# A change to a kernel

A Trainium2 kernel in Tile. Each change is traced through the code before it is run; then its result is given, and at the end why.

## The reference

~~~python
import numpy as np
import jax
import jax.numpy as jnp
def _softmax(x, axis=-1):
    return jax.nn.softmax(x, axis=axis)
def _gelu(x):
    return jax.nn.gelu(x, approximate=True)
def _silu(x):
    return jax.nn.silu(x)
def _sigmoid(x):
    return jax.nn.sigmoid(x)
def _layernorm(x, axis=-1, eps=1e-5):
    m = jnp.mean(x, axis=axis, keepdims=True)
    v = jnp.var(x, axis=axis, keepdims=True)
    return (x - m) / jnp.sqrt(v + eps)
def _scatter_add(tgt, idx, src, axis=0):
    return tgt.at[idx].add(src)
def _segment_sum(src, seg, n):
    return jax.ops.segment_sum(src, seg, n)
kernel_name = 'mk_rec_standalone_d1_rec_9f20fc'
def setup_inputs(seed: int = 0):
    np.random.seed(seed)
    _w = jnp.asarray
    def _rec_inputs():
        import jax
        import jax.numpy as jnp
        _rk = jax.random.key(seed)
        r_sparse_embedding = -9.29491e-06 + 0.100016 * jax.random.normal(jax.random.fold_in(_rk, 1), (1024, 39, 64), jnp.float32)
        return r_sparse_embedding
    r_sparse_embedding = _rec_inputs()
    def _L0_rec_setup():
        import jax, jax.numpy as jnp
        import numpy as np
        B, F, E = (2048, 39, 64)
        HID = [64, 64, 64]
        def _cin_layer(Xk, X0, W, b):
            O = W.shape[0]
            Hk, Fdim = (Xk.shape[1], X0.shape[1])
            Wr = W.reshape(O, Hk, Fdim)
            return jnp.einsum('bhe,bfe,ohf->boe', Xk, X0, Wr) + b[None, :, None]
        key = jax.random.key(seed)
        ks = jax.random.split(key, 10)
        x = jax.random.normal(ks[0], (B, F, E), dtype=jnp.float32) * 0.1
        in0, in12 = (F * F, F * HID[0])
        W0 = jax.random.normal(ks[1], (HID[0], in0), dtype=jnp.float32) * 0.02
        b0 = jnp.zeros((HID[0],), dtype=jnp.float32)
        W1 = jax.random.normal(ks[2], (HID[1], in12), dtype=jnp.float32) * 0.02
        b1 = jnp.zeros((HID[1],), dtype=jnp.float32)
        W2 = jax.random.normal(ks[3], (HID[2], in12), dtype=jnp.float32) * 0.02
        b2 = jnp.zeros((HID[2],), dtype=jnp.float32)
        fc_w = jax.random.normal(ks[4], (1, sum(HID)), dtype=jnp.float32) * 0.05
        fc_b = jnp.zeros((1,), dtype=jnp.float32)
        return {'sparse_embedding': x, 'W0': W0, 'b0': b0, 'W1': W1, 'b1': b1, 'W2': W2, 'b2': b2, 'fc_w': fc_w, 'fc_b': fc_b}
    _L0_rec_all = _L0_rec_setup()
    _L0_rec_in = {k: v for k, v in _L0_rec_all.items() if k in ('W0', 'b0', 'W1', 'b1', 'W2', 'b2', 'fc_w', 'fc_b', )}
    del _L0_rec_all
    return {
        "r_sparse_embedding": r_sparse_embedding,
        "L0_rec_W0": _L0_rec_in["W0"],
        "L0_rec_b0": _L0_rec_in["b0"],
        "L0_rec_W1": _L0_rec_in["W1"],
        "L0_rec_b1": _L0_rec_in["b1"],
        "L0_rec_W2": _L0_rec_in["W2"],
        "L0_rec_b2": _L0_rec_in["b2"],
        "L0_rec_fc_w": _L0_rec_in["fc_w"],
        "L0_rec_fc_b": _L0_rec_in["fc_b"],
    }
def reference(r_sparse_embedding, L0_rec_W0, L0_rec_b0, L0_rec_W1, L0_rec_b1, L0_rec_W2, L0_rec_b2, L0_rec_fc_w, L0_rec_fc_b):
    import jax
    import jax.numpy as jnp
    def _L0_rec_ref(sparse_embedding, W0, b0, W1, b1, W2, b2, fc_w, fc_b):
        import jax, jax.numpy as jnp
        import numpy as np
        B, F, E = (2048, 39, 64)
        HID = [64, 64, 64]
        def _cin_layer(Xk, X0, W, b):
            O = W.shape[0]
            Hk, Fdim = (Xk.shape[1], X0.shape[1])
            Wr = W.reshape(O, Hk, Fdim)
            return jnp.einsum('bhe,bfe,ohf->boe', Xk, X0, Wr) + b[None, :, None]
        X0 = sparse_embedding
        Xk = X0
        outs = []
        for W, b in ((W0, b0), (W1, b1), (W2, b2)):
            Xk = _cin_layer(Xk, X0, W, b)
            outs.append(Xk.sum(axis=-1))
        cin_output = jnp.concatenate(outs, axis=-1)
        return cin_output @ fc_w.T + fc_b
    y = _L0_rec_ref(r_sparse_embedding, L0_rec_W0, L0_rec_b0, L0_rec_W1, L0_rec_b1, L0_rec_W2, L0_rec_b2, L0_rec_fc_w, L0_rec_fc_b)
    return y
~~~

## The kernel

This version passes the check below.

~~~python
from contextlib import ExitStack
import concourse.bass as bass
import concourse.tile as tile
from concourse import mybir
from concourse._compat import with_exitstack
F32 = mybir.dt.float32
I32 = mybir.dt.int32
AF = mybir.ActivationFunctionType
ALU = mybir.AluOpType
AX = mybir.AxisListType
B, F, E, H = 1024, 39, 64, 64
FH = F * H
FT = F + 1
NG = 3
K = NG * F
NX = 128 - K
NT = 5
STEP = (0, 2, 2, 3, 1)
BASE = (0, 35, 11, 1, 17)
OFFSET = (0, 1, 3, 2, -1)
ONLY = 9
PAIRS = ((0, 1), (0, 2), (3, 1), (3, 2), (0, 4), (3, 4))
NPAIR = len(PAIRS)
SQUARE = 32
NCHUNK = NPAIR + 2
MM = 512
SUB = 1024
BLK = 2048
NA = 10
NQ = NA // 2
NW = 3
NF = F // NW
BB = BLK // E
SB = SUB // E
NBLK = B // BB
NTAB = 3
NY = 3
YB = B // 4
U_STEPS = ((10, -29), (20, -8), (23, -2), (25, -36), (28, 32))
V_STEPS = ((0, -3), (20, 6), (25, 33), (28, -35), (31, -39))
def label(i, row):
    if row < K:
        return (row % F + BASE[i] + STEP[i] * (row // F)) % F
    e = row - K
    if i == NT - 1 and e < ONLY:
        return F
    return 3 * e + (e >= ONLY) + (e > ONLY) + OFFSET[i]
def small_labels(r):
    u = 4 + r + 2 * min(r, 23) + sum(by for at, by in U_STEPS if r >= at)
    return u, u + sum(by for at, by in V_STEPS if r >= at)
def split(labels, taken):
    rows = []
    for row, ab in enumerate(labels):
        key = tuple(sorted(ab))
        if key not in taken:
            taken.add(key)
            rows.append((row, *ab))
    runs = []
    while rows:
        n = 1
        if len(rows) > 1:
            by = [y - x for x, y in zip(rows[0], rows[1])]
            kind = (rows[0][1] == rows[0][2], rows[0][2] == F)
            while (
                n < len(rows)
                and by[0] == 1
                and by[1] > 0
                and by[2] == (0 if kind[1] else by[1])
                and [y - x for x, y in zip(rows[n - 1], rows[n])] == by
                and (rows[n][1] == rows[n][2], rows[n][2] == F) == kind
            ):
                n += 1
        row, p, q = rows[0]
        runs.append((row, n, p, q, by[1] if n > 1 else 1, by[2] if n > 1 else 1))
        rows = rows[n:]
    return runs
_taken = set()
RUNS = [
    split([(label(i, row), label(k, row)) for row in range(128)], _taken) for i, k in PAIRS
]
RUNS.append(split([small_labels(r) for r in range(SQUARE)], _taken))
RUNS.append(split([(small_labels(r)[0], F) for r in range(SQUARE)], _taken))
assert _taken == {(a, b) for a in range(F) for b in range(a, FT)}
assert max(2 * s + b for s, b in zip(STEP, BASE)) <= F
@with_exitstack
def cin_kernel(ctx: ExitStack, tc: tile.TileContext, x, w0t, b0, w1, b1, w2, b2, fc_w, fc_b, out):
    nc = tc.nc
    PSUM = bass.MemoryType.PSUM
    DRAM = bass.MemoryType.DRAM
    const = ctx.enter_context(tc.tile_pool(name="const", bufs=1))
    dram = ctx.enter_context(tc.tile_pool(name="dram", bufs=1, space=DRAM))
    prods = ctx.enter_context(tc.tile_pool(name="prods", bufs=4))
    psum = ctx.enter_context(tc.tile_pool(name="psum", bufs=8, space=PSUM))
    ctx.enter_context(tc.manual_schedule())
    xv = x.rearrange("b f e -> f b e")
    xd = [dram.tile([2 * FT, BLK], F32, name=f"xd{k}") for k in range(NTAB)]
    xh = [dram.tile([F, SUB], F32, name=f"xh{k}") for k in range(2)]
    def bank(name):
        return psum.tile([128, MM], F32, name=name, tag="po")
    def load(n, engine=nc.sync):
        first = n % 2 * FT
        engine.dma_start(
            xd[n // 2 % NTAB][first : first + F].rearrange("f (b e) -> f b e", e=E),
            xv[:, n * BB : (n + 1) * BB, :],
        )
    def gather_rows(dst, table, k):
        nc.gpsimd.indirect_dma_start(
            dst, None, table, bass.IndirectOffsetOnAxis(ap=lists[:, k : k + 1], axis=0)
        )
    def roll(n, tiles=range(NT)):
        for i in tiles:
            k = n % 2 * NT + i
            gather_rows(rt[n % 2][:, i], xd[n // 2 % NTAB][: FT if k < NT else 2 * FT], k)
    def roll_small(n):
        table = xd[n // 2 % NTAB].rearrange("f (t c) -> (f t) c", c=SUB)
        for k, dst in enumerate((ut, vt)):
            gather_rows(dst[n // 2 % 2], table, 2 * NT + k)
    wa = const.tile([128, NCHUNK, 3 * H], F32, name="wa")
    columns = const.tile([128, 3], F32, name="columns")
    v2 = const.tile([128, 128], F32, name="v2")
    v2v = v2.rearrange("p (low s b) -> p low s b", s=2, b=32)
    twice = const.tile([128, H, 2], F32, name="twice")
    b2s = const.tile([H, 1], F32, name="b2s")
    b1s = const.tile([128, 1], F32, name="b1s")
    b0s = const.tile([128, 1], F32, name="b0s")
    fc0s = columns[:, 1:2]
    fcb = const.tile([NY * 32, 1], F32, name="fcb")
    wfin = const.tile([H + F, 1], F32, name="wfin")
    kfin = const.tile([NY * 32, 1], F32, name="kfin")
    lists = const.tile([128, 2 * NT + 2], I32, name="lists")
    rt = [const.tile([128, NT, BLK], F32, name=f"r{k}") for k in range(2)]
    ut = [const.tile([128, SUB], F32, name=f"u{k}") for k in range(2)]
    vt = [const.tile([128, SUB], F32, name=f"v{k}") for k in range(2)]
    ones = const.tile([16, 2, 128], F32, name="ones")
    ones1 = const.tile([16, 2, 128], F32, name="ones1")
    ones0 = const.tile([16, 2, 128], F32, name="ones0")
    both = const.tile([128, F * FT], F32, name="both")
    pairs = const.tile([128, NCHUNK, 128], F32, name="pairs")
    unit = const.tile([128, 128], F32, name="unit")
    def product(n, c, cols=slice(0, BLK), p=None):
        if p is None:
            p = prods.tile([128, BLK], F32, name="p", tag="p")
        if c < NPAIR:
            i, k = PAIRS[c]
            r = rt[n % 2]
            nc.vector.tensor_tensor(p[:, cols], r[:, i, cols], r[:, k, cols], ALU.mult)
        else:
            nc.vector.tensor_tensor(p[:, 0:SUB], ut[n // 2 % 2], vt[n // 2 % 2], ALU.mult)
        return p
    prep = tc.tile_pool(name="prep", bufs=1)
    with prep as prep:
        w2s = prep.tile([128, FH // 2], F32, name="w2s")
        w1s = prep.tile([128, FH // 2], F32, name="w1s")
        w0s = prep.tile([NW * F, NF * H], F32, name="w0s")
        flat = prep.tile([128, 4, NA, 32], F32, name="flat")
        fcrow = prep.tile([1, 3 * H], F32, name="fcrow")
        fcrow2 = prep.tile([1, 2, H, 2], F32, name="fcrow2")
        fc2 = prep.tile([128, H], F32, name="fc2")
        warm = prep.tile([1, 1], F32, name="warm")
        place = prep.tile([128, 1], I32, name="place")
        apart = prep.tile([128, 128], I32, name="apart")
        shifts = prep.tile([128, 3, NT], F32, name="shifts")
        steps_at = prep.tile([128, 2, 5], F32, name="steps_at")
        steps_by = prep.tile([128, 2, 5], F32, name="steps_by")
        lane = prep.tile([128, 1], I32, name="lane")
        parity = prep.tile([128, 2], I32, name="parity")
        mask = prep.tile([128, 2], F32, name="mask")
        nc.vector.memset(ones, 1.0)
        nc.vector.memset(fc2, 0.0)
        nc.vector.memset(v2, 0.0)
        nc.vector.memset(warm, 0.0)
        nc.vector.memset(wfin[0:H], 1.0)
        nc.sync.dma_start(fcrow, fc_w)
        def load_half(k):
            nc.scalar.dma_start(
                xh[k].rearrange("f (b e) -> b f e", e=E), x[k * SB : (k + 1) * SB]
            )
        nc.scalar.dma_start(w2s, w2.rearrange("o (s n) -> (o s) n", s=2))
        load_half(0)
        nc.scalar.dma_start(w0s, w0t.rearrange("b (s a) h -> (b s) (a h)", s=NW))
        nc.scalar.dma_start(w1s, w1.rearrange("o (s n) -> (o s) n", s=2))
        load_half(1)
        nc.gpsimd.iota(place, pattern=[[0, 1]], base=0, channel_multiplier=1)
        nc.gpsimd.iota(apart, pattern=[[1, 128]], base=0, channel_multiplier=-1)
        nc.scalar.copy(warm, warm)
        nc.scalar.copy(
            pairs.rearrange("p c n -> p (c n)"),
            nc.const_aps.tensor(0.0, (128, NCHUNK * 128), F32),
        )
        pv = [bank("pv") for _ in range(2)]
        pt = [bank("pt") for _ in range(2)] + pv
        idle = bank("idle")
        pw = [bank("pw") for _ in range(2)]
        small = bank("small")
        def spin(n=1, cols=MM // 2):
            for _ in range(n):
                nc.tensor.matmul(
                    idle[:, 0:cols],
                    nc.const_aps.tensor(1.0, (128, 128), F32),
                    nc.const_aps.tensor(1.0, (128, cols), F32),
                    start=True,
                    stop=True,
                )
        spin()
        tmp = prep.tile([128, 16], F32, name="tmp")
        wide = prep.tile([128, 5, NT], F32, name="wide")
        fields_of = prep.tile([128, NT], F32, name="fields_of")
        used = [0]
        def new():
            used[0] += 1
            return tmp[:, used[0] - 1 : used[0]]
        def step(x, at, by, out=None):
            out = new() if out is None else out
            nc.vector.tensor_scalar(out, x, at, by, ALU.is_ge, ALU.mult)
            return out
        def fused(out, x, scalar, y, op0, op1):
            nc.vector.scalar_tensor_tensor(out, x, scalar, y, op0, op1)
        row, j, f0, late, v, extra = (new() for _ in range(6))
        nc.vector.tensor_scalar(parity[:, 1:2], place, 1, None, ALU.bitwise_and)
        nc.gpsimd.tensor_copy(mask[:, 1:2], parity[:, 1:2])
        nc.gpsimd.tensor_scalar(mask[:, 0:1], mask[:, 1:2], -1.0, 1.0, ALU.mult, ALU.add)
        for i in range(NT):
            at = OFFSET[i] - 3 * K + (0 if i < NT - 1 else -F)
            for k, by in enumerate((STEP[i], BASE[i], at)):
                nc.gpsimd.memset(shifts[:, k, i : i + 1], float(by))
        one = ones[0:1, 0, 0:1]
        def double(dst, src):
            for s in range(2):
                nc.gpsimd.tensor_copy(dst[:, :, s], src)
        def turn(dst, row):
            nc.tensor.matmul(dst, row, one, start=True, stop=True)
        def turn_row(h, at, row, k):
            turn(small[h : h + H, at : at + 1], row[:, k * H : k * H + H])
        def turn_twice(at, row, k):
            turn(small[:, at : at + 1], row[:, k].rearrange("p h s -> p (h s)"))
        double(fcrow2[:, 1], fcrow[:, 2 * H : 3 * H])
        double(fcrow2[:, 0], fcrow[:, H : 2 * H])
        for k, series in enumerate((U_STEPS, V_STEPS)):
            for i, (at, by) in enumerate(series):
                nc.gpsimd.memset(steps_at[:, k, i : i + 1], float(at))
                nc.gpsimd.memset(steps_by[:, k, i : i + 1], float(by))
        bothv = both.rearrange("p (a b) -> p a b", b=FT)
        nc.gpsimd.memset(bothv[0:H, :, F], 0.0)
        for h in (0, H):
            turn_row(h, 1, fcrow, 0)
        for at, k in ((0, 1), (6, 0)):
            turn_twice(at, fcrow2, k)
        turn_row(0, 2, fcrow, 2)
        spin(1, MM // 4)
        nc.vector.tensor_copy(row, place)
        step(row, F, 1.0, j)
        step(row, K + ONLY, 1.0, late)
        fused(j, row, 2.0 * F, j, ALU.is_ge, ALU.add)
        fused(v, row, float(K + ONLY + 1), late, ALU.is_ge, ALU.add)
        step(row, K, 1.0, extra)
        fused(f0, j, -float(F), row, ALU.mult, ALU.add)
        fused(v, row, 3.0, v, ALU.mult, ALU.add)
        nc.vector.tensor_scalar(wide[:, 0], shifts[:, 1], f0, None, ALU.add)
        nc.vector.tensor_scalar(wide[:, 3], shifts[:, 2], v, None, ALU.add)
        fused(wide[:, 1], shifts[:, 0], j, wide[:, 0], ALU.mult, ALU.add)
        nc.vector.tensor_scalar(
            wide[:, 3, NT - 1 : NT], wide[:, 3, NT - 1 : NT], late, float(F), ALU.mult, ALU.add
        )
        nc.vector.tensor_scalar(fc2[:, 0::32], mask, small[:, 0:1], None, ALU.mult)
        step(wide[:, 1], F, -float(F), wide[:, 2])
        nc.vector.tensor_tensor(wide[:, 1], wide[:, 1], wide[:, 2], ALU.add)
        nc.vector.tensor_tensor(wide[:, 4], wide[:, 3], wide[:, 1], ALU.subtract)
        fused(fields_of, wide[:, 4], extra, wide[:, 1], ALU.mult, ALU.add)
        nc.vector.tensor_copy(lists[:, 0:NT], fields_of)
        nc.vector.tensor_scalar(lists[:, NT : 2 * NT], fields_of, float(FT), None, ALU.add)
        def fill_ones(k, engine, src):
            engine.dma_start(xd[k][F::FT].rearrange("r (p c) -> p r c", c=128), src)
        nc.vector.tensor_scalar(unit, apart, 0, None, ALU.is_equal)
        for h in (0, H):
            rows = slice(h, h + H)
            nc.vector.tensor_copy(
                twice[rows], unit[rows, rows].unsqueeze(2).to_broadcast([H, H, 2])
            )
        r, most, seat, far = (new() for _ in range(4))
        both_of = prep.tile([128, 2], F32, name="both_of")
        jumps = prep.tile([128, 2], F32, name="jumps")
        nc.vector.tensor_scalar(lane, place, SQUARE - 1, None, ALU.bitwise_and)
        nc.vector.tensor_copy(r, lane)
        step(row, 32.0, 1.0, seat)
        nc.vector.tensor_scalar(steps_at, steps_at, r, None, ALU.is_le)
        nc.vector.tensor_scalar(most, r, 23.0, 2.0, ALU.min, ALU.mult)
        halves = [slice(0, SUB), slice(SUB, BLK)]
        for k, cols in enumerate(halves):
            for i in range(4):
                gather_rows(rt[0][:, i, cols], xh[k], i)
        load(1, nc.gpsimd)
        blocks = prep.tile([128, 2, 320], F32, name="blocks")
        w2v = w2s.rearrange("p (h f) -> p h f", f=F)
        for k in range(2):
            for u in range(2):
                f0 = u * 19 + k * 10
                nc.tensor.matmul(
                    pv[k][H * u : H * u + H, 0:320],
                    fc2,
                    w2v[:, :, f0 : f0 + 10],
                    start=True,
                    stop=True,
                )
        spin()
        def turn_w0(k):
            n = min(128, NF * H - k * 128)
            nc.tensor.transpose(
                pw[k // 4][0:n, k % 4 * NW * F : (k % 4 + 1) * NW * F],
                w0s[:, k * 128 : k * 128 + n],
                unit[0 : NW * F, 0 : NW * F],
            )
        for k in range(2):
            nc.vector.transpose(
                blocks[:, k].rearrange("p (f h) -> p f h", h=32),
                pv[k][:, 0:320].rearrange("p (h f) -> p f h", f=10),
            )
        nc.vector.tensor_tensor(steps_at, steps_at, steps_by, ALU.mult)
        fused(seat, row, 96.0, seat, ALU.is_ge, ALU.add)
        step(row, 64.0, 2.0 * FT - 1.0, far)
        nc.vector.tensor_reduce(jumps, steps_at, AX.X, ALU.add)
        fused(most, r, 4.0, most, ALU.add, ALU.add)
        column = blocks.rearrange("h k (f j) -> h (k f) j", j=32)[:, :, 0]
        def spread_v2(u, lo, n):
            rows = slice(H * u, H * u + H)
            nc.tensor.matmul(
                pv[u][:, 0:n],
                twice[rows].rearrange("p h s -> p (h s)"),
                column[rows, lo : lo + n],
                start=True,
                stop=True,
            )
        spread_v2(0, 0, 20)
        spread_v2(1, 1, 19)
        for k in range(7):
            turn_w0(k)
        for u, at, low, lo, n in ((0, 0, 1, 0, 20), (1, 0, 1, 20, 12), (1, 12, 0, 0, 7)):
            nc.vector.tensor_tensor(
                v2v[:, low, :, lo : lo + n],
                pv[u][:, at : at + n].unsqueeze(1).to_broadcast([128, 2, n]),
                mask.unsqueeze(2).to_broadcast([128, 2, n]),
                ALU.mult,
            )
        nc.vector.tensor_scalar(v2v[:, 0, :, F - 32], mask, small[:, 6:7], None, ALU.mult)
        both3 = both.rearrange("p (s a b) -> p s a b", s=NW, b=FT)
        for k, n in enumerate((8, 5)):
            for t in range(2):
                m = (n + 1 - t) // 2
                nc.scalar.copy(
                    both3[0:H, :, 8 * k + t : 8 * k + t + 2 * m - 1 : 2, 0:F],
                    pw[k][H * t : H * t + H, 0 : m * NW * F].rearrange(
                        "h (a b s) -> h s a b", b=F, s=NW
                    ),
                )
        nc.vector.tensor_tensor(seat, seat, far, ALU.add)
        nc.vector.tensor_tensor(both_of[:, 0:1], most, jumps[:, 0:1], ALU.add)
        nc.vector.tensor_tensor(both_of[:, 1:2], both_of[:, 0:1], jumps[:, 1:2], ALU.add)
        nc.vector.tensor_scalar(lists[:, 2 * NT :], both_of, 2.0, seat, ALU.mult, ALU.add)
        w1v = w1s.rearrange("o (h f) -> o h f", f=F)
        groups = [(k, min(NA * k, F - NA)) for k in range(4)]
        for k, a in groups:
            nc.tensor.matmul(
                pt[k][:, 0 : 32 * NA],
                v2,
                w1v[:, :, a : a + NA],
                start=True,
                stop=True,
            )
        for k, a in groups:
            nc.vector.transpose(
                flat[:, k], pt[k][:, 0 : 32 * NA].rearrange("p (h f) -> p f h", f=NA)
            )
        for k, a in groups:
            new = NA * k - a
            rows = slice(NA * k, a + NA)
            copy = nc.scalar.copy if k < 3 else nc.vector.tensor_copy
            copy(bothv[H:128, rows, 0:32], flat[H:128, k, new:])
            if k > 1:
                first = slice(0, 3) if k == 2 else slice(k, k + 1)
                nc.scalar.copy(
                    bothv[H:128, NA * first.start : rows.stop, 32:FT].rearrange(
                        "h (k a) b -> h k a b", k=first.stop - first.start
                    ),
                    flat[0:H, first, new:, 0 : FT - 32],
                )
        first = [prods.tile([128, BLK], F32, name="p", tag="p") for _ in range(3)]
    def weight_rows(c):
        for at, n, a, b, sa, sb in RUNS[c]:
            out = pairs[:, c, at : at + n]
            def diagonal(p, q, sp, sq):
                at, by = p * FT + q, sp * FT + sq
                return both[:, at : at + by * (n - 1) + 1 : by]
            if b == F or a == b:
                nc.scalar.copy(out, diagonal(a, b, sa, sb))
            else:
                nc.vector.tensor_tensor(
                    out, diagonal(a, b, sa, sb), diagonal(b, a, sb, sa), ALU.add
                )
    def spread(c):
        for n in (SQUARE, 2 * SQUARE):
            nc.scalar.copy(pairs[:, c, n : 2 * n], pairs[:, c, 0:n])
    turned = []
    def weight_turn(c):
        place = len(turned) % 4 * 128
        if not place:
            tr = bank("tr")
        else:
            tr = turned[-1]
        turned.append(tr)
        nc.tensor.transpose(tr[:, place : place + 128], pairs[:, c], unit)
        nc.scalar.copy(wa[:, c, 0 : 2 * H], tr[:, place : place + 2 * H])
        nc.scalar.copy(wa[:, c, 2 * H :], tr[:, place : place + H])
    work = ctx.enter_context(tc.tile_pool(name="work", bufs=2))
    sums = const.tile([H + F, B], F32, name="sums")
    po, g = {}, {}
    def open_block(n):
        if n not in po:
            po[n] = [bank("po") for _ in range(BLK // MM)]
    def multiply(n, c, p, quarters=range(BLK // MM)):
        open_block(n)
        for m in quarters:
            side = m % 2 * H
            nc.tensor.matmul(
                po[n][m],
                wa[:, c, side : side + 2 * H],
                p[:, bass.ts(m, MM)],
                start=n % 2 == 0 and c == 0,
                stop=n % 2 == 1 and c == NPAIR - 1,
            )
    def join(n, p):
        open_block(n + 1)
        def tiles(t, side):
            rows = slice(SQUARE * t, SQUARE * t + SQUARE)
            return rows, po[n + t // 2][2 * t % 4 + side]
        for side in range(2):
            for t in range(4):
                for half in range(2):
                    rows, dst = tiles(t, side)
                    at = (side + half) * H
                    nc.tensor.matmul(
                        dst[half * H : half * H + H],
                        wa[rows, NPAIR, at : at + H],
                        p[rows, bass.ts(side, MM)],
                        start=t >= 2,
                        stop=t < 2 and half == side,
                    )
        for t in range(4):
            for side in range(2):
                rows, dst = tiles(t, side)
                half = (1 - side) * H
                nc.tensor.matmul(
                    dst[half : half + H],
                    wa[rows, NPAIR + 1, H : 2 * H],
                    ut[n // 2 % 2][rows, bass.ts(side, MM)],
                    start=False,
                    stop=t < 2,
                )
    def fields(n):
        g[n] = []
        for m in range(BLK // SUB):
            gt = work.tile([H + F, SUB], F32, name="g", tag="g")
            nc.scalar.copy(gt[H : H + F], rt[n % 2][0:F, 0, bass.ts(m, SUB)])
            g[n].append(gt)
    def finish_bank(n, m, z):
        one, other = slice(m % 2 * H, m % 2 * H + H), slice((m + 1) % 2 * H, (m + 1) % 2 * H + H)
        nc.scalar.activation(z[one], po[n][m][other], AF.Identity, bias=fc0s[other])
        at = bass.ts(m % 2, MM)
        return lambda: nc.vector.scalar_tensor_tensor(
            g[n][m // 2][0:H, at], po[n][m][one], b0s[one], z[one], ALU.add, ALU.mult
        )
    def finish(n):
        z = [work.tile([128, MM], F32, name="z", tag="z") for _ in range(BLK // SUB)]
        then = [finish_bank(n, m, z[m // 2]) for m in range(BLK // MM)]
        for m in range(BLK // MM):
            then[m]()
            if m % 2:
                b_at = n * BB + m // 2 * SB
                nc.vector.tensor_reduce(
                    sums[:, b_at : b_at + SB],
                    g[n][m // 2].rearrange("p (b e) -> p b e", e=E),
                    AX.X,
                    ALU.add,
                )
    def finish_quarter(n, m):
        z = work.tile([128, MM], F32, name="z", tag="z")
        finish_bank(n, m, z)()
        b_at = n * BB + m * MM // E
        nc.vector.tensor_reduce(
            sums[:, b_at : b_at + MM // E],
            g[n][m // 2][:, bass.ts(m % 2, MM)].rearrange("p (b e) -> p b e", e=E),
            AX.X,
            ALU.add,
        )
    def last_weights(pk):
        for low, at, n in ((1, 0, 32), (0, 32, F - 32)):
            nc.tensor.matmul(
                pk[at : at + n, 0:1], v2v[:, low, 0, 0:n], b1s, start=True, stop=True
            )
        fc1 = v2v[:, 0, 0, F - 32 : FT - 32]
        total = pk[0 : NY * 32, 1:2]
        nc.tensor.matmul(total, b1s.to_broadcast([128, NY * 32]), fc1, start=True, stop=False)
        nc.tensor.matmul(
            total, b2s.to_broadcast([H, NY * 32]), columns[0:H, 2:3], start=False, stop=True
        )
        nc.scalar.copy(wfin[H : H + F], pk[0:F, 0:1])
        nc.scalar.activation(kfin, total, AF.Identity, bias=fcb, scale=float(E))
    AHEAD = 4
    TAIL = 2
    steps = []
    for n in range(0, NBLK, 2):
        steps += [(n, c) for c in range(NPAIR + 1)] + [(n + 1, c) for c in range(NPAIR)]
    over = {at: n for at, (n, c) in enumerate(steps) if c == NPAIR - n % 2}
    p = {}
    for k, (n, c) in enumerate(steps[:3]):
        p[n, c] = first[k]
        if k != 1:
            weight_rows(c)
        if not k:
            weight_turn(c)
            spin()
        if k < 2:
            for m in range(2):
                product(n, c, slice(m * MM, (m + 1) * MM), p[n, c])
                if not k and not m:
                    weight_rows(steps[1][1])
        else:
            product(n, c, halves[0], p[n, c])
    nc.scalar.copy(columns[0:H, 1:3], small[0:H, 1:3])
    nc.scalar.copy(fc0s[H:128], small[H:128, 1:2])
    for n, c in steps[:3]:
        product(n, c, halves[1], p[n, c])
    n, c = steps[3]
    weight_rows(c)
    p[n, c] = product(n, c, halves[0])
    product(n, c, halves[1], p[n, c])
    def fill_table():
        nc.scalar.copy(ones0, ones)
        fill_ones(0, nc.sync, ones0)
        for k in (1, 0):
            nc.sync.dma_start(xd[0][0:F, halves[k]], xh[k])
        roll(0, (4,))
        roll_small(0)
        roll(1)
        for h in (0, H):
            nc.gpsimd.dma_start(b0s[h : h + H], b0.rearrange("(h o) -> h o", o=1))
        nc.gpsimd.dma_start(b1s, b1.rearrange("(h o) -> h o", o=1).to_broadcast([H, 2]))
        nc.gpsimd.dma_start(b2s, b2.rearrange("(h o) -> h o", o=1))
        nc.gpsimd.dma_start(
            fcb, fc_b.rearrange("(p o) -> p o", o=1).to_broadcast([NY * 32, 1])
        )
        fill_ones(2, nc.gpsimd, ones)
    for k, (n, c) in enumerate(steps[:3]):
        multiply(n, c, p[n, c], (0,))
        if k < 2:
            weight_turn(steps[k + 1][1])
        if k == 0:
            fill_table()
        multiply(n, c, p[n, c], (1,))
    for at, (n, c) in enumerate(steps[:-TAIL]):
        if c == 0 and 2 <= n and n + 4 < NBLK:
            load(n + 4)
        quarters = range(BLK // MM)
        if at < 3:
            quarters = quarters[2:]
        if at < NPAIR and at > 1:
            multiply(n, c, p[n, c], quarters[:1])
            weight_turn(steps[at + 1][1])
            quarters = quarters[1:]
            if at == NPAIR - 1:
                multiply(n, c, p[n, c], quarters[:2])
                weight_turn(NPAIR + 1)
                quarters = quarters[2:]
        if c == NPAIR:
            join(n, p.pop((n, c)))
        else:
            multiply(n, c, p.pop((n, c)), quarters)
        if not at:
            fields(0)
            nc.scalar.copy(ones1, ones)
            fill_ones(1, nc.sync, ones1)
            for k in (2, 3):
                load(k)
        if at == NPAIR - 2:
            weight_rows(NPAIR + 1)
            for k in (NPAIR, NPAIR + 1):
                spread(k)
        if at - 1 in over:
            finish(over[at - 1])
            fields(over[at - 1] + 1)
        if at + AHEAD < len(steps):
            n, c = steps[at + AHEAD]
            if at + AHEAD <= NPAIR:
                weight_rows(c)
            p[n, c] = product(n, c)
            if c == NPAIR - 1 and n + 2 < NBLK:
                roll(n + 2)
                if n % 2 == 0:
                    roll_small(n + 2)
                if n < 2:
                    load(n + 4, nc.gpsimd)
    for m in range(BLK // MM):
        for n, c in steps[-TAIL:]:
            multiply(n, c, p[n, c], (m,))
        finish_quarter(NBLK - 1, m)
    last_weights(bank("pk"))
    y = const.tile([NY * 32, YB], F32, name="y")
    yl = const.tile([1, YB], F32, name="yl")
    outv = out.rearrange("(t b) o -> t (b o)", b=YB)
    done = YB - MM // E
    py = bank("py")
    for t in range(NY):
        nc.tensor.matmul(
            py[32 * t : 32 * t + 32, 0:YB],
            wfin.to_broadcast([H + F, 32]),
            sums[:, t * YB : t * YB + YB],
            start=True,
            stop=True,
        )
    nc.scalar.activation(y, py[0 : NY * 32, 0:YB], AF.Identity, bias=kfin)
    nc.sync.dma_start(outv[0:NY], y[0 : NY * 32 : 32])
    for lo, hi in ((0, done), (done, YB)):
        py = bank("py")[0:1, 0 : hi - lo]
        nc.tensor.matmul(
            py, wfin, sums[:, NY * YB + lo : NY * YB + hi], start=True, stop=True
        )
        if hi < YB:
            nc.scalar.activation(yl[:, lo:hi], py, AF.Identity, bias=kfin[0:1])
        else:
            nc.vector.tensor_scalar(yl[:, lo:hi], py, kfin[0:1], None, ALU.add)
    nc.scalar.dma_start(outv[NY : NY + 1], yl)
def kernel(
    r_sparse_embedding,
    L0_rec_W0,
    L0_rec_b0,
    L0_rec_W1,
    L0_rec_b1,
    L0_rec_W2,
    L0_rec_b2,
    L0_rec_fc_w,
    L0_rec_fc_b,
):
    import numpy as np
    import concourse.bacc as bacc
    from concourse.bass_utils import run_bass_kernel_spmd
    ins = {
        "x": r_sparse_embedding,
        "w0t": np.asarray(L0_rec_W0).reshape(H, F, F).transpose(2, 1, 0),
        "b0": L0_rec_b0,
        "w1": L0_rec_W1,
        "b1": L0_rec_b1,
        "w2": L0_rec_W2,
        "b2": L0_rec_b2,
        "fc_w": L0_rec_fc_w,
        "fc_b": L0_rec_fc_b,
    }
    nc = bacc.Bacc("TRN2", target_bir_lowering=False, num_devices=1)
    arrays, args = {}, []
    for name, a in ins.items():
        a = np.ascontiguousarray(a)
        arrays[f"in_{name}"] = a
        args.append(
            nc.dram_tensor(f"in_{name}", a.shape, mybir.dt.from_np(a.dtype), kind="ExternalInput").ap()
        )
    args.append(nc.dram_tensor("out_y", (B, 1), F32, kind="ExternalOutput").ap())
    with tile.TileContext(nc) as tc:
        cin_kernel(tc, *args)
    r = run_bass_kernel_spmd(nc, [arrays], core_ids=[0])
    return r.results[0]["out_y"]
~~~

## The check

Each version is built for the chip and then run in the instruction-level simulator with its race detector on. The run must end, and the outputs must be finite and agree with the reference within bounds. A version can fail by a data race, a semaphore race, a deadlock, NaN or inf, wrong values, a read of memory that it has not written, or a refusal by the build. The simulator fills memory that was never written with NaN and refuses most reads of bytes that still belong to an earlier tile. Tile gives a tile its slot at its first write; tiles of one tag take their slots in the order in which the code first writes them, while other ready work may be reordered; a deadlock over slots is found when the kernel is built.

## Change 1, to the kernel above

~~~diff
--- before.py
+++ after.py
@@ -94,7 +94,7 @@
     ctx.enter_context(tc.manual_schedule())
     xv = x.rearrange("b f e -> f b e")
     xd = [dram.tile([2 * FT, BLK], F32, name=f"xd{k}") for k in range(NTAB)]
-    xh = [dram.tile([F, SUB], F32, name=f"xh{k}") for k in range(2)]
+    xh = [dram.tile([FT, SUB], F32, name=f"xh{k}") for k in range(2)]
     def bank(name):
         return psum.tile([128, MM], F32, name=name, tag="po")
     def load(n, engine=nc.sync):
@@ -173,7 +173,7 @@
         nc.sync.dma_start(fcrow, fc_w)
         def load_half(k):
             nc.scalar.dma_start(
-                xh[k].rearrange("f (b e) -> b f e", e=E), x[k * SB : (k + 1) * SB]
+                xh[k][0:F].rearrange("f (b e) -> b f e", e=E), x[k * SB : (k + 1) * SB]
             )
         nc.scalar.dma_start(w2s, w2.rearrange("o (s n) -> (o s) n", s=2))
         load_half(0)
@@ -270,6 +270,10 @@
         nc.vector.tensor_scalar(lists[:, NT : 2 * NT], fields_of, float(FT), None, ALU.add)
         def fill_ones(k, engine, src):
             engine.dma_start(xd[k][F::FT].rearrange("r (p c) -> p r c", c=128), src)
+        for k in range(2):
+            nc.gpsimd.dma_start(
+                xh[k][F:FT].rearrange("r (p c) -> p r c", c=128), ones[0:8, 0:1]
+            )
         nc.vector.tensor_scalar(unit, apart, 0, None, ALU.is_equal)
         for h in (0, H):
             rows = slice(h, h + H)
@@ -287,8 +291,10 @@
         halves = [slice(0, SUB), slice(SUB, BLK)]
         for k, cols in enumerate(halves):
             for i in range(4):
-                gather_rows(rt[0][:, i, cols], xh[k], i)
+                gather_rows(rt[0][:, i, cols], xh[k][0:F], i)
         load(1, nc.gpsimd)
+        for k, cols in enumerate(halves):
+            gather_rows(rt[0][:, NT - 1, cols], xh[k], NT - 1)
         blocks = prep.tile([128, 2, 320], F32, name="blocks")
         w2v = w2s.rearrange("p (h f) -> p h f", f=F)
         for k in range(2):
@@ -536,8 +542,7 @@
         nc.scalar.copy(ones0, ones)
         fill_ones(0, nc.sync, ones0)
         for k in (1, 0):
-            nc.sync.dma_start(xd[0][0:F, halves[k]], xh[k])
-        roll(0, (4,))
+            nc.sync.dma_start(xd[0][0:F, halves[k]], xh[k][0:F])
         roll_small(0)
         roll(1)
         for h in (0, H):
@@ -575,6 +580,7 @@
             multiply(n, c, p.pop((n, c)), quarters)
         if not at:
             fields(0)
+        if at == 2:
             nc.scalar.copy(ones1, ones)
             fill_ones(1, nc.sync, ones1)
             for k in (2, 3):
~~~

### Trace

1. The hunks, in order.
 - `xh` grows from `[F, SUB]` to `[FT, SUB]`: two DRAM tiles of 40 rows by 1024 fp32.
 - `load_half` writes `xh[k][0:F]`.
 - Two gpsimd DMAs write `xh[k][F:FT]` from `ones[0:8, 0:1]`.
 - The gathers for tiles 0 to 3 of block 0 take `xh[k][0:F]` as the table. Two new gathers fill `rt[0][:, 4, cols]` from the whole of `xh[k]`, after `load(1, nc.gpsimd)`.
 - `fill_table` copies `xh[k][0:F]` to `xd[0]` and loses `roll(0, (4,))`.
 - The `ones1` copy, `fill_ones(1, ...)`, `load(2)` and `load(3)` move from `if not at:` to `if at == 2:`.

2. Shape of the ones row. `xh[k][F:FT]` is `[1, 1024]`; `"r (p c) -> p r c"` with c=128 gives `[8, 1, 128]`. The source `ones[0:8, 0:1]` of a `[16, 2, 128]` tile is also `[8, 1, 128]`. Both are F32, so there is no cast. The writer of `ones` is `nc.vector.memset(ones, 1.0)` near the top of prep, well ahead in program order. Legal and initialised.

3. Does every row of `xh[k]` have a writer before the new gathers? Rows 0 to 38 come from `load_half(k)` on the scalar queue, and row 39 from the new gpsimd DMA. Both stand before `gather_rows(rt[0][:, NT - 1, cols], xh[k], NT - 1)`. The Trainium skill's DMA page says that one queue does not order two DMAs and that the completion semaphore must be waited on; the dependency is through a named tile, for which the semaphores are generated. This closes.

4. Indices of tile 4. `label(4, row)` for row < 117 is `(row % 39 + 17 + row // 39) % 39`, so 0 to 38. For e = 0..8 it is F = 39, the ones row. For e = 9 it is 27+1+0-1 = 27, and for e = 10 it is 30+1+1-1 = 31. All lie below FT = 40, which is the height of the new table. `lists[:, 4:5]` is part of the `lists[:, 0:NT]` copy, issued before the gathers. Tiles 0 to 3 have their largest extra label at e = 10: 30+1+1+3 = 35, below F = 39, so `xh[k][0:F]` suffices.

5. Does the removed `roll(0, (4,))` leave something unfilled? It wrote `rt[0][:, 4]`, 2048 columns. The two new gathers cover 0:1024 and 1024:2048. The first reader is `product(0, 4)`, at loop trip at = 0 through `steps[4]`, later in program order. `xd[0]` still receives its ones rows through `fill_ones(0, ...)` and rows 0 to 38 through the two copies, before `roll_small(0)`; rows 40 to 78 come from `load(1)`. Nothing is lost here.

6. The moved block. Which trip first reads what it writes? `load(2)` has first = 0 and the table `xd[2 // 2 % 3]` = `xd[1]`. `load(3)` has first = 40 and the same `xd[1]`. `fill_ones(1, ...)` writes rows 39 and 79 of `xd[1]`. Together they are all of the initial writes to `xd[1]`: `load(1)` goes to `xd[0]`, and `fill_table` touches `xd[0]` and, through `fill_ones(2, ...)`, `xd[2]`.

7. Readers of `xd[1]`. `steps` is built for n = 0 as (0,0)..(0,6) at indices 0 to 6 and (1,0)..(1,5) at 7 to 12. `AHEAD = 4`. By hand:
 - at = 0: `steps[4]` = (0, 4). `c == NPAIR - 1` means c == 5, so no roll.
 - at = 1: `steps[5]` = (0, 5). After `product(0, 5)` the condition holds and n + 2 = 2 < 32, so `roll(2)` is issued. It gathers five tiles from `xd[2 // 2 % NTAB][:FT]` = `xd[1][:40]`. As n % 2 == 0, `roll_small(2)` also gathers twice from the whole of `xd[1]`, 80 rows in 1024-column halves. Then `load(4, nc.gpsimd)` writes `xd[2]`.
 - at = 2: only now come the `ones1` copy, `fill_ones(1, ...)`, `load(2)` and `load(3)`.
 In the earlier text these writes stood at at = 0, one trip ahead of `roll(2)`.

8. Could anything place the writes ahead of these gathers? The gathers are traced before any write of `xd[1]` exists, so no read-after-write edge can be drawn; the later writes become dependants of the reads. Besides, `manual_schedule()` is entered. The `if at == 2:` block stands before the product and roll section of its own trip, but that trip is one later than the roll. No other line writes `xd[1]` first. The suspicion is confirmed: seven gathers read a DRAM tile that no instruction has written.

9. A middle trip and the end. For n = 1, index 12 = (1, 5) is reached at at = 8, and `roll(3)` reads `xd[1]` after the loads of at = 2. Later tables: `load(6)` at the c == 0 trip of n = 2, at = 13, writes `xd[0]`, and `roll(6)` comes much later. The last blocks follow the same stride. Only block 2 is affected, together with its small tiles `ut[1]` and `vt[1]`, which blocks 2 and 3 share.

10. What shows first? The gathered bytes would be the never-written NaN fill, on every schedule. The access itself comes before any arithmetic on it: a gather from a tile without a first write, hence without a slot. NaN in `rt[0]` and then in the sums would be the later symptom, and a race with `load(2)` is not the case, as that write depends on the read.

11. Weighing. The ones row, the table heights, the indices and the lost `roll(0, (4,))` all close. The shift from at = 0 to at = 2 jumps over `roll(2)` and `roll_small(2)` at at = 1, which is certain. The forecast is a read of memory that was never written, with NaN in the output as the second possibility should the read itself be let through.

Verdict before the run: it reads memory that it has not written, or goes out of bounds (chance of passing: 3 in 100).

### Result

The version produced NaN or inf.

~~~text
NonfiniteError: xd1_69 has 262144 nan elements, 100% of the runs that the gather moves
~~~

## Trying a fix

Steps 6 to 8 found it: `xd1_69` is `xd[1]`, and the 262144 elements are 128 rows by 2048 columns, the first gather of `roll(2)`. Its writers must precede trip 1's roll; testing for trip 1 keeps them later than trip 0.

~~~diff
--- before.py
+++ after.py
@@ -581,5 +581,5 @@
         if not at:
             fields(0)
-        if at == 2:
+        if at == 1:
             nc.scalar.copy(ones1, ones)
             fill_ones(1, nc.sync, ones1)
~~~

In trip 1 the block stands before the product and roll section, so `fill_ones(1, ...)`, `load(2)` and `load(3)` write all 80 rows of `xd[1]` ahead of `roll(2)` and `roll_small(2)`, which then depend on them. The sync queue's order is that of the passing kernel, and no space is added. The remaining risk is a race that the NaN stop hid, from the two ones DMAs or the tile 4 gathers on gpsimd. Chance of passing: 83 in 100.

The patched version passed the check.

The pass confirms the first writes of `xd[1]` at trip 1, together with the xh ones row and the tile 4 gathers; no hunk was tested alone, and the patched version was not run on a chip. The patch cures the fault: the table is filled before `roll(2)`. It gives up one of the two trips by which the change delayed the fill. The printed code shows no second place to mend.

## Why change 1 failed

The deciding rule comes from the code and the check's description: a read traced before the first write gets no dependency on it, and unwritten memory is NaN. Before the change the trip 0 writes stood ahead of the roll, so the gathers depended on them. A chip would be harmed too, by the code alone: blocks 2 and 3 would be computed from, or share small tiles of, whatever the DRAM held. That is not run.

The trace in hindsight. The cause was right, but the forecast put a refused read first, while the check reported NaN in what the gather moves. Steps 6 to 8 decided it.

Step 10 is false in "a gather from a tile without a first write, hence without a slot", given as the first report. The tile was readable, and the NaN was found in the gather. Step 11 repeats this order, with NaN "as the second possibility". Step 10 rested on a guess about the slot.

The result settles the doubt over which symptom shows first. The pass of the patched version supports steps 2 to 5.

To carry over. When the first writes of a tile, such as a rotating DRAM table, move to a later loop trip, find the trip at which its first reads are issued, those of a look-ahead included; the writes of the bytes that a read takes must stand above that read in program order. A never-written table may be reported as NaN moved by the gather.
